# A change to a kernel

A Trainium2 kernel in raw Bass for eight cores. Each change is traced through the code before it is run; then its result is given, and at the end why.

## The inputs

From the reference program:

~~~python
kernel_name = 'mk_prb_d1_jaxref_1024_f3efc2'
def setup_inputs(seed: int = 0):
    np.random.seed(seed)
    _w = jnp.asarray
    def _L0_attn_setup():
        import jax, jax.numpy as jnp
        import numpy as np
        NUM_HEADS = 16
        DIM = 1024
        HARMONICS = 32
        B, L = (2, 2048)
        def holo_linear(x, basis, phase, amp):
            resonance = jnp.einsum('bli,hi->blh', x, basis)
            w = amp * jnp.cos(phase)
            return jnp.einsum('blh,oh->blo', resonance, w)
        key = jax.random.key(seed)
        ks = jax.random.split(key, 13)
        two_pi = 2.0 * np.pi
        def make_proj(k0, k1):
            basis = jax.random.normal(k0, (HARMONICS, DIM), dtype=jnp.float32)
            basis = basis / jnp.linalg.norm(basis, axis=1, keepdims=True)
            phase = jax.random.normal(k1, (DIM, HARMONICS), dtype=jnp.float32) * two_pi
            amp = jnp.ones((DIM, HARMONICS), dtype=jnp.float32) / HARMONICS
            return (basis, phase, amp)
        x = jax.random.normal(ks[0], (B, L, DIM), dtype=jnp.float32)
        bq, pq, aq = make_proj(ks[1], ks[2])
        bk, pk, ak = make_proj(ks[3], ks[4])
        bv, pv, av = make_proj(ks[5], ks[6])
        bo, po, ao = make_proj(ks[7], ks[8])
        return {'x': x, 'basis_q': bq, 'phase_q': pq, 'amp_q': aq, 'basis_k': bk, 'phase_k': pk, 'amp_k': ak, 'basis_v': bv, 'phase_v': pv, 'amp_v': av, 'basis_o': bo, 'phase_o': po, 'amp_o': ao}
    _L0_attn_in = _L0_attn_setup()
    def _L0_ffn_setup():
        import jax, jax.numpy as jnp
        import numpy as np
        B, S, D = (1, 2048, 1024)
        E, K, F = (8, 2, 1408)
        NS = 2
        SCALE = 2.5
        def _swiglu_mlp(x, wg, wu, wd):
            return jax.nn.silu(x @ wg) * (x @ wu) @ wd
        key = jax.random.key(seed)
        ks = jax.random.split(key, 8)
        s = 0.02
        return {'hidden_states': jax.random.normal(ks[0], (B, S, D), jnp.float32), 'gate_w': jax.random.normal(ks[1], (E, D), jnp.float32) * s, 'w_gate': jax.random.normal(ks[2], (E, D, F), jnp.float32) * s, 'w_up': jax.random.normal(ks[3], (E, D, F), jnp.float32) * s, 'w_down': jax.random.normal(ks[4], (E, F, D), jnp.float32) * s, 'sw_gate': jax.random.normal(ks[5], (D, F * NS), jnp.float32) * s, 'sw_up': jax.random.normal(ks[6], (D, F * NS), jnp.float32) * s, 'sw_down': jax.random.normal(ks[7], (F * NS, D), jnp.float32) * s}
    _L0_ffn_in = _L0_ffn_setup()
    _d = {
        "L0_attn_x": _L0_attn_in["x"],
        "L0_attn_basis_q": _L0_attn_in["basis_q"],
        "L0_attn_phase_q": _L0_attn_in["phase_q"],
        "L0_attn_amp_q": _L0_attn_in["amp_q"],
        "L0_attn_basis_k": _L0_attn_in["basis_k"],
        "L0_attn_phase_k": _L0_attn_in["phase_k"],
        "L0_attn_amp_k": _L0_attn_in["amp_k"],
        "L0_attn_basis_v": _L0_attn_in["basis_v"],
        "L0_attn_phase_v": _L0_attn_in["phase_v"],
        "L0_attn_amp_v": _L0_attn_in["amp_v"],
        "L0_attn_basis_o": _L0_attn_in["basis_o"],
        "L0_attn_phase_o": _L0_attn_in["phase_o"],
        "L0_attn_amp_o": _L0_attn_in["amp_o"],
        "L0_ffn_gate_w": _L0_ffn_in["gate_w"],
        "L0_ffn_w_gate": _L0_ffn_in["w_gate"],
        "L0_ffn_w_up": _L0_ffn_in["w_up"],
        "L0_ffn_w_down": _L0_ffn_in["w_down"],
        "L0_ffn_sw_gate": _L0_ffn_in["sw_gate"],
        "L0_ffn_sw_up": _L0_ffn_in["sw_up"],
        "L0_ffn_sw_down": _L0_ffn_in["sw_down"],
    }
    _x0 = _d["L0_attn_x"]
    _d["L0_attn_x"] = jax.random.normal(jax.random.fold_in(jax.random.key(seed), 1), (8, 2048, 1024), dtype=_x0.dtype)
    del _x0
    return _d
~~~

## The kernel

This version passes the check below. Parts that the changes do not touch are left out, as marked.

~~~python
import numpy as np
from contextlib import ExitStack
import concourse.bass as bass
import concourse.mybir as mybir
from concourse.bass_utils import run_bass_kernel_spmd
F32 = mybir.dt.float32
BF16 = mybir.dt.bfloat16
I32 = mybir.dt.int32
AF = mybir.ActivationFunctionType
ALU = mybir.AluOpType
AX = mybir.AxisListType.X
T = 2048
D = 1024
NC8 = 8
NT = 16
NTG = 4
NHEAD = 16
HARM = 32
E = 8
NFM = 11
NMOE = E * NFM
NFS = 22
NHID = NMOE + NFS
GSZ = 4
BIG = 100.0
EPS_LN = 1e-5
TWO_PI = 6.283185307179586
HALF_PI = 1.5707963267948966
INV_2PI = 1.0 / TWO_PI
PI_LO = 3.1415925
FBLK = ((0, 512), (512, 512), (1024, 384))
MT = NT
WPIECES = ((0, 1), (2, 3), (4,), (5,))
NG = NHEAD // 4
STEPS = [(qb, g, kc, pr) for qb in range(NTG) for g in range(NG)
         for kc in range(NT) for pr in range(2)]
NSTEP = len(STEPS)
NUNIT = NFS * NTG
FILL0, FILL1 = 30, 500
WDA = 8
def blocks_done(s):
    return max(0, min(4 * NUNIT, (s + 1 - FILL0) * 4 * NUNIT // (FILL1 - FILL0)))
def units_at(s, part):
    return [q // 4 for q in range(blocks_done(s - 1), blocks_done(s)) if q % 4 == part]
C_BQ, C_BK, C_BV, C_BO, C_GW, C_PH, C_AM, NPAR = 0, 256, 512, 768, 1024, 1088, 2112, 3136
SEM_NAMES = (
# ... lines 47 to 52 left out
    "t_st", "a_exp", "t_pv", "v_pv", "v_rn", "t_ro", "a_ro",
    "dws0", "dws1", "dwd", "t_xg", "a_th", "v_h", "t_xu", "v_gl",
    "dxa", "dxb", "t_dn", "v_o", "doa", "dob",
    "t_g", "t_u", "t_gt", "t_x0", "t_x1", "t_y", "a_si", "a_x0", "a_x1", "a_y",
    "v_g", "v_gt", "v_y", "d_g0", "g_scd", "dwe0", "dwe1",
) + tuple(f"d_g1_{e}" for e in range(8)) + tuple(f"d_sc_{e}" for e in range(8))
def build_nc():
    nc = bass.Bass("TRN2", target_bir_lowering=False)
    x_h = nc.dram_tensor("x", [T, D], F32, kind="ExternalInput")
    par_h = nc.dram_tensor("par", [128, NPAR], F32, kind="ExternalInput")
    w_gate_h = nc.dram_tensor("w_gate", [E, D, 1408], F32, kind="ExternalInput")
    w_up_h = nc.dram_tensor("w_up", [E, D, 1408], F32, kind="ExternalInput")
    w_down_h = nc.dram_tensor("w_down", [E, 1408, D], F32, kind="ExternalInput")
    sw_gate_h = nc.dram_tensor("sw_gate", [D, 2816], F32, kind="ExternalInput")
    sw_up_h = nc.dram_tensor("sw_up", [D, 2816], F32, kind="ExternalInput")
    sw_down_h = nc.dram_tensor("sw_down", [2816, D], F32, kind="ExternalInput")
    out_h = nc.dram_tensor("out", [T, D], F32, kind="ExternalOutput")
    xn_d = nc.dram_tensor("xn_d", [T, D], BF16, kind="Internal")
    list_d = nc.dram_tensor("list_d", [128 * 128, 2], F32, kind="Internal")
    def sb(name, shape, dtype, stack, side=None):
        if side is None:
            return stack.enter_context(nc.sbuf_tensor(name, shape, dtype))
        return stack.enter_context(nc.sbuf_tensor(name, shape, dtype, side=side))
    def pt(name, shape, dtype, stack):
        return stack.enter_context(nc.psum_tensor(name, shape, dtype))
# ... lines 78 to 87 left out
    list_sb = sb("list_sb", [128, 256], F32, so)
    tok_idx = sb("tok_idx", [128, 128], I32, so)
    ntile = sb("ntile", [128, 8], I32, so)
    w_bd = sb("w_bd", [128, D], BF16, so)
    reso4 = sb("reso4", [128, T], BF16, so)
    st1 = ExitStack()
    sb("scratch_gap", [128, 2 * T], BF16, st1)
    w_bf = sb("w_bf", [128, 4 * 256], BF16, st1)
    w_am = sb("w_am", [32, 512], BF16, st1)
    basq = sb("basq", [128, NC8 * HARM], BF16, st1)
# ... lines 98 to 150 left out
    g_all = sb("g_all", [128, NFS * T], BF16, st_g)
# ... lines 152 to 170 left out
    hg = [sb(f"hg{b}", [128, 512], F32, st_a) for b in range(2)]
# ... lines 172 to 174 left out
    p_f = [pt(f"p_f{b}", [128, 512], F32, st2p) for b in range(2)]
# ... lines 176 to 184 left out
    st4.close()
    st_g.close()
    st5 = ExitStack()
    xg0 = sb("xg0", [128, D], BF16, st5)
    xg1 = [sb(f"xg1_{b}", [128, D], BF16, st5) for b in range(2)]
    xgT0 = [sb(f"xgT0_{b}", [128, D], BF16, st5) for b in range(2)]
    xgT1 = [sb(f"xgT1_{b}", [128, D], BF16, st5) for b in range(2)]
    silu = [sb(f"silu{b}", [128, 512], BF16, st5) for b in range(2)]
    g_tm = [sb(f"g_tm{b}", [128, 1408], BF16, st5) for b in range(2)]
    gT = [sb(f"gT{b}", [128, 1408], BF16, st5) for b in range(2)]
    y_sb = [sb(f"y_sb{b}", [128, D], F32, st5) for b in range(2)]
    weg, weu, wed = [], [], []
    for b in range(2):
        side = "right" if b == 0 else None
        weg.append(sb(f"weg{b}", [128, NC8 * 1408], BF16, st5, side=side))
        weu.append(sb(f"weu{b}", [128, NC8 * 1408], BF16, st5, side=side))
        wed.append(sb(f"wed{b}", [128, NFM * D], BF16, st5))
    st5p = ExitStack()
    p_g = [pt(f"p_g{b}", [128, 512], F32, st5p) for b in range(2)]
    p_u = [pt(f"p_u{b}", [128, 512], F32, st5p) for b in range(2)]
    p_y = [pt(f"p_y{b}", [128, 512], F32, st5p) for b in range(2)]
    p_gt = pt("p_gt", [128, 1024], BF16, st5p)
    p_xt = pt("p_xt", [128, 1024], BF16, st5p)
    st5p.close()
    st5.close()
    so.close()
    def v3(th):
        return th.ap().rearrange("p (i e) -> p i e", e=8)
    def b3(th16):
        return bass.AP(th16, 0, [[16, 128], [1, 16], [0, 8]])
    def fm(th, c, tg):
        return th[:, c * T + tg * 512: c * T + tg * 512 + 512]
    def expert_tiles(eng, count, tile, rest):
        def go(t):
            tile(t)
            if t + 1 < MT:
                with eng.If_cmp(count, t + 1, "IS_GT"):
                    go(t + 1)
                with eng.Else():
                    rest(t + 1)
            else:
                rest(MT)
        go(0)
    def tile_counts(eng):
        regs = [eng.alloc_register(f"nt{e}_{eng.engine.name}") for e in range(E)]
        for e in range(E):
            eng.reg_load(regs[e], ntile[0:1, e:e + 1])
        return regs
    def slot_col(th, e, t, w=1):
        return th[:, (e * MT + t) * w:(e * MT + t + 1) * w]
    def weight_piece(e, j):
        b = e % 2
        if j < 4:
            dst, src = (weg[b], w_gate_h) if j < 2 else (weu[b], w_up_h)
            c0 = (j % 2) * 4
            return (dst.ap()[:, c0 * 1408:(c0 + 4) * 1408].rearrange("p (c f) -> p c f", c=4),
                    src[e, c0 * 128:(c0 + 4) * 128, :].rearrange("(c p) f -> p c f", p=128))
        f0, f1 = (0, 6) if j == 4 else (6, NFM)
        return (wed[b].ap()[:, f0 * D:f1 * D].rearrange("p (c f) -> p c f", c=f1 - f0),
                w_down_h[e, f0 * 128:f1 * 128, :].rearrange("(c p) f -> p c f", p=128))
    def wd_chunk(f):
        return (wd_a, f * D) if f < WDA else (wd_b, (f - WDA) * D)
    def tensor_program(te, S):
# ... lines 248 to 334 left out
        def scores(s):
            qb, g, kc, pr = STEPS[s]
            if s >= 2:
                te.wait_ge(S["a_exp"], s - 1)
            for j in range(2):
                r0 = 32 * (2 * pr + j)
                mm = te.matmul(p_s[pr][:, j * 512:(j + 1) * 512],
                               resk4[r0:r0 + 32, kc * 128:(kc + 1) * 128],
                               qp[r0:r0 + 32, g * T + qb * 512:g * T + qb * 512 + 512],
                               start=True, stop=True)
            mm.then_inc(S["t_st"], 1)
# ... lines 346 to 361 left out
        def gate_up_block(q):
# ... lines 363 to 370 left out
            elif part == 2 and m >= 1:
                te.wait_ge(S["v_gl"], m)
            ws = ws_g if part < 2 else ws_u
            for c in range(4 * (part % 2), 4 * (part % 2) + 4):
# ... lines 375 to 397 left out
        for tg in range(NTG):
# ... lines 399 to 407 left out
            mm.then_inc(S["t_ro"], 1)
        te.wait_ge(S["dwd"], 16)
        for i in range(NT):
            if i >= 2:
                te.wait_ge(S["v_o"], i - 1)
            for f in range(NFS):
                if i == 0 and f == WDA:
                    te.wait_ge(S["dwd"], 48)
                wd, off = wd_chunk(f)
                for half in range(2):
                    te.matmul(p_o[i % 2][:, half * 512:half * 512 + 512],
                              g_all[:, f * T + i * 128:f * T + i * 128 + 128],
                              wd[:, off + half * 512:off + half * 512 + 512],
                              start=(f == 0), stop=False)
            if i % 4 == 0:
                te.wait_ge(S["a_ro"], i // 4 + 1)
            for half in range(2):
                mm = te.matmul(p_o[i % 2][:, half * 512:half * 512 + 512],
                               reso4[:, i * 128:(i + 1) * 128],
                               w_bd[:, half * 512:half * 512 + 512], start=False, stop=True)
            mm.then_inc(S["t_dn"], 1)
        counts = tile_counts(te)
        te.wait_ge(S["v_o"], NT)
        def x_transposes(bank, src, done):
            for c in range(NC8):
                mm = te.transpose(bank[:, c * 128:(c + 1) * 128], src[:, c * 128:(c + 1) * 128],
                                  ident_bf[:])
            mm.then_inc(done, 1)
        te.wait_ge(S["d_g0"], 16)
        x_transposes(p_gt, xg0, S["t_x0"])
        for e in range(E):
            b = e % 2
            k0 = e * MT
            def tile(t):
                k = k0 + t
                if t == 0:
                    te.wait_ge(S["dwe0"] if b == 0 else S["dwe1"], 96 * (e // 2 + 1))
                    te.wait_ge(S["a_x0"], e + 1)
                    xT = xgT0[b]
                else:
                    te.wait_ge(S["a_x1"], 15 * e + t)
                    xT = xgT1[t % 2]
                def gate_up(blk):
                    n = 3 * k + blk
                    f0, fn = FBLK[blk]
                    if n >= 2:
                        te.wait_ge(S["a_si"], max(n - 1, 3 * k0))
                    for c in range(NC8):
                        mm = te.matmul(p_g[n % 2][:, 0:fn], xT[:, c * 128:(c + 1) * 128],
                                       weg[b][:, c * 1408 + f0:c * 1408 + f0 + fn],
                                       start=(c == 0), stop=(c == NC8 - 1))
                    mm.then_inc(S["t_g"], 1)
                    if n >= 2:
                        te.wait_ge(S["v_g"], max(n - 1, 3 * k0))
                    for c in range(NC8):
                        mm = te.matmul(p_u[n % 2][:, 0:fn], xT[:, c * 128:(c + 1) * 128],
                                       weu[b][:, c * 1408 + f0:c * 1408 + f0 + fn],
                                       start=(c == 0), stop=(c == NC8 - 1))
                    mm.then_inc(S["t_u"], 1)
                def g_transposes(blk, bank):
                    te.wait_ge(S["v_g"], 3 * k + blk + 1)
                    f0, fn = FBLK[blk]
                    for q in range(fn // 128):
                        mm = te.transpose(bank[:, q * 128:(q + 1) * 128],
                                          g_tm[k % 2][:, f0 + q * 128:f0 + (q + 1) * 128],
                                          ident_bf[:])
                    mm.then_inc(S["t_gt"], 1)
                def down(lo, hi):
                    for f in range(lo, hi):
                        for half in range(2):
                            mm = te.matmul(p_y[half][:, :], gT[k % 2][:, f * 128:(f + 1) * 128],
                                           wed[b][:, f * D + half * 512:f * D + half * 512 + 512],
                                           start=(f == 0), stop=(f == NFM - 1))
                            if f == NFM - 1:
                                mm.then_inc(S["t_y"], 1)
                gate_up(0)
                gate_up(1)
                if k >= 1:
                    te.wait_ge(S["v_gt"], 3 * k)
                if t >= 1:
                    te.wait_ge(S["a_x0"], min(e + 2, E))
                g_transposes(0, p_gt)
                gate_up(2)
                if k >= 1:
                    te.wait_ge(S["a_x1"], 15 * e + t)
                g_transposes(1, p_xt)
                te.wait_ge(S["v_gt"], 3 * k + 1)
                if k >= 1:
                    te.wait_ge(S["a_y"], k)
                    te.wait_ge(S["v_y"], k)
                down(0, 4)
                g_transposes(2, p_gt)
                te.wait_ge(S["v_gt"], 3 * k + 2)
                down(4, 8)
                if t + 1 < MT:
                    te.wait_ge(S[f"d_g1_{e}"], 16 * (t + 1))
                    x_transposes(p_xt, xg1[(t + 1) % 2], S["t_x1"])
                te.wait_ge(S["v_gt"], 3 * k + 3)
                if t == 0 and e + 1 < E:
                    te.wait_ge(S["d_g0"], 16 * (e + 2))
                    x_transposes(p_gt, xg0, S["t_x0"])
                down(8, NFM)
            def rest(n):
                te.wait_ge(S["t_y"], 2 * (k0 + n))
                if n < MT:
                    te.sem_inc(S["t_g"], 3 * (MT - n))
                    te.sem_inc(S["t_u"], 3 * (MT - n))
                    te.sem_inc(S["t_gt"], 3 * (MT - n))
                    te.sem_inc(S["t_y"], 2 * (MT - n))
                if n < MT - 1:
                    te.sem_inc(S["t_x1"], MT - 1 - n)
            expert_tiles(te, counts[e], tile, rest)
    def vector_program(v, S):
        own = 0
        def chain(inst):
            nonlocal own
            own += 1
            inst.then_inc(S["v_self"], 1)
# ... lines 526 to 532 left out
        def stats(i):
            b = i % 2
            v.wait_ge(S[f"dx{i % 4}"], 16 * (i // 4 + 1))
            chain(v.bn_stats(bst[b][:, 0:6], x_tm[i % 4][:, 0:512]))
            chain(v.bn_stats(bst[b][:, 6:12], x_tm[i % 4][:, 512:1024]))
            v.wait_ge(S["v_self"], own)
            v.bn_aggr(mv[b][:], bst[b][:]).then_inc(S["v_bn"], 1)
        def rstd_nbias(i):
            b = i % 2
            v.wait_ge(S["a_sd"], i + 1)
            if i >= 2:
                v.wait_ge(S["a_xn"], i - 1)
            chain(v.reciprocal(rstd[b][:], std[b][:]))
            v.wait_ge(S["v_self"], own)
            v.tensor_scalar(nbias[b][:], mv[b][:, 0:1], rstd[b][:], -1.0, ALU.mult,
                            ALU.mult).then_inc(S["v_nb"], 1)
        v.wait_ge(S["d_par"], 16)
        P = par[:, C_PH:C_PH + 1024]
# ... lines 551 to 567 left out
        v.tensor_scalar(cw_t[:], cw_t[:], PI_LO, -PI_LO, ALU.min,
                        ALU.max).then_inc(S["v_cwred"], 1)
        def col(c0, n):
            return par[:, c0:c0 + NC8 * n].rearrange("p (c h) -> p c h", c=NC8)
# ... lines 572 to 575 left out
        for dst, c0 in ((bask4, C_BK), (baso4, C_BO)):
# ... lines 577 to 582 left out
        v.tensor_copy(rhs_v[:, :, 8:16],
                      gwd.ap().rearrange("p (c h) -> p c h", c=NC8)).then_inc(S["v_params"], 1)
        v.wait_ge(S["a_sin"], 1)
        v.tensor_tensor(w_bf[:], cw_f[:], par[:, C_AM:C_AM + 1024],
                        ALU.mult).then_inc(S["v_w"], 1)
        stats(0)
        rstd_nbias(0)
# ... lines 590 to 597 left out
        def logits_out(i):
            v.wait_ge(S["t_g8"], i + 1)
            v.tensor_reduce(lg_all[:, i * 8:(i + 1) * 8],
                            bass.AP(p_g8[i % 2], 0, [[512, 128], [1, 8], [8, 2]]), AX, ALU.add)
            v.tensor_copy(resv[:, i * HARM:(i + 1) * HARM],
                          p_g8[i % 2][:, 16:48]).then_inc(S["v_lg"], 1)
        def project_out(tg):
            v.wait_ge(S["t_k"], tg + 1)
            v.tensor_copy(resk4[:, tg * 512:(tg + 1) * 512], p_q[0][:, :]).then_inc(S["v_k"], 1)
            for g in (0, 2):
                v.wait_ge(S["t_qp"], 4 * tg + g + 1)
                v.tensor_copy(qp[:, g * T + tg * 512:g * T + tg * 512 + 512],
                              p_q[0][:, :]).then_inc(S["v_qp"], 1)
            v.wait_ge(S["v_k"], tg + 1)
            chain(v.tensor_reduce(colmax[:, 4 + tg:5 + tg], resk4[:, tg * 512:(tg + 1) * 512], AX,
                                  ALU.max, apply_absolute_value=True))
        def q_max(tg):
            v.wait_ge(S["a_qp"], 2 * (tg + 1))
            v.wait_ge(S["v_qp"], 2 * (tg + 1))
            chain(v.tensor_reduce(
                colmax[:, tg:tg + 1],
                bass.AP(qp, tg * 512, [[NG * T, 128], [T, NG], [1, 512]]),
                mybir.AxisListType.XY, ALU.max, apply_absolute_value=True))
# ... lines 621 to 647 left out
        v.tensor_reduce(cm2[:], colmax.ap().rearrange("p (k t) -> p k t", k=2), AX,
                        ALU.max).then_inc(S["v_cm"], 1)
        v.wait_ge(S["t_cm"], 1)
        chain(v.tensor_reduce(mrow[:, 0:2], p_g8[0][0:1, 0:256].rearrange("p (k t) -> p k t", k=2),
                              AX, ALU.max))
        v.wait_ge(S["v_self"], own)
        v.tensor_tensor(mval[:], mrow[:, 0:1], mrow[:, 1:2], ALU.mult).then_inc(S["v_mval"], 1)
        v.wait_ge(S["t_bb"], 1)
        v.tensor_single_scalar(bias128[:], p_g8[0][:, 256:257], -4.0,
                               ALU.mult).then_inc(S["v_bias"], 1)
        v.wait_ge(S["v_lg"], NT)
        chain(v.tensor_reduce(m16[:], v3(lg_all), AX, ALU.max))
# ... lines 660 to 717 left out
        v.tensor_tensor(slot_ent.ap().rearrange("p (i e w) -> p i e w", e=8, w=2)[:, :, :, 1],
                        v3(comb_all), b3(rw16), ALU.mult).then_inc(S["v_comb"], 1)
        v.wait_ge(S["t_rk"], 2)
        chain(v.tensor_copy(rank[:], p_f[0][:, 0:128]))
# ... lines 722 to 731 left out
        chain(v.tensor_tensor(rank[:], rank[:], spos[:], ALU.subtract))
        v.tensor_single_scalar(ntile[:], nrow_i[:], 1, ALU.max).then_inc(S["v_nt"], 1)
        v.wait_ge(S["v_self"], own)
        chain(v.tensor_tensor(rank[:], rank[:], msk[:], ALU.mult))
# ... lines 736 to 750 left out
        def swish(m):
            b = m % 2
            v.wait_ge(S["a_th"], m + 1)
            if m >= 2:
                v.wait_ge(S["v_gl"], m - 1)
            v.scalar_tensor_tensor(hg[b][:], th[b][:], 1.0, p_f[0][:, :], ALU.add,
                                   ALU.mult).then_inc(S["v_h"], 1)
        def swiglu(m):
            b, f, tg = m % 2, m // NTG, m % NTG
            v.wait_ge(S["t_xu"], m + 1)
            v.wait_ge(S["v_h"], m + 1)
            v.scalar_tensor_tensor(g_all[:, f * T + tg * 512:f * T + tg * 512 + 512], hg[b][:],
                                   0.5, p_f[1][:, :], ALU.mult,
                                   ALU.mult).then_inc(S["v_gl"], 1)
        def take_pair(n, pr):
            r0 = 64 * pr
            v.wait_ge(S["t_pv"], 32 * n + 31 + pr)
            if n >= 1:
                v.wait_ge(S["v_rn"], n)
            v.tensor_copy(r_sb[r0:r0 + 64, :], p_pv[pr][r0:r0 + 64, :]).then_inc(S["v_pv"], 1)
            v.tensor_copy(z_sb[r0:r0 + 64, :],
                          p_pv[pr][64 - r0:128 - r0, :]).then_inc(S["v_pv"], 1)
        def invert(n, part):
            v.wait_ge(S["v_pv"], 4 * n + 4)
            if n >= 1:
                v.wait_ge(S["v_rn"], n)
            chain(v.reciprocal(rz[:, part * 128:part * 128 + 128],
                               z_sb[:, part * 128:part * 128 + 128]))
        def normalise(n):
            qb, g = n // NG, n % NG
            v.wait_ge(S["v_self"], own)
            v.wait_ge(S["t_pv"], 32 * n + 32)
            v.tensor_tensor(qp[:, g * T + qb * 512:g * T + qb * 512 + 512], r_sb[:], rz[:],
                            ALU.mult).then_inc(S["v_rn"], 1)
        v.wait_ge(S["dxn0"], 128)
        v.wait_ge(S["dxn1"], 128)
# ... lines 787 to 803 left out
        for i in range(NT):
            b = i % 2
            v.wait_ge(S["dxa"] if b == 0 else S["dxb"], 16 * (i // 2 + 1))
            if i >= 2:
                v.wait_ge(S["doa"] if b == 0 else S["dob"], 16 * (i // 2))
            v.wait_ge(S["t_dn"], i + 1)
            v.tensor_tensor(o4[b][:], x4[b][:], p_o[b][:, :], ALU.add).then_inc(S["v_o"], 1)
        counts = tile_counts(v)
        for e in range(E):
            k0 = e * MT
            def tile(t):
                k = k0 + t
                def glu(blk):
                    n = 3 * k + blk
                    f0, fn = FBLK[blk]
                    v.wait_ge(S["t_u"], n + 1)
                    v.wait_ge(S["a_si"], n + 1)
                    if blk == 0 and k >= 2:
                        v.wait_ge(S["t_gt"], max(3 * (k - 1), 3 * k0))
                    v.scalar_tensor_tensor(g_tm[k % 2][:, f0:f0 + fn], silu[n % 2][:, 0:fn],
                                           list_sb[:, 2 * k + 1:2 * k + 2],
                                           p_u[n % 2][:, 0:fn],
                                           ALU.mult, ALU.mult).then_inc(S["v_g"], 1)
                def g_copy(blk, bank):
                    f0, fn = FBLK[blk]
                    v.wait_ge(S["t_gt"], 3 * k + blk + 1)
                    if blk == 0 and k >= 2:
                        v.wait_ge(S["t_y"], max(2 * (k - 1), 2 * k0))
                    v.tensor_copy(gT[k % 2][:, f0:f0 + fn], bank[:, 0:fn]).then_inc(S["v_gt"], 1)
                glu(0)
                glu(1)
                g_copy(0, p_gt)
                glu(2)
                g_copy(1, p_xt)
                g_copy(2, p_gt)
                v.wait_ge(S["t_y"], 2 * k + 2)
                if t >= 2:
                    v.wait_ge(S[f"d_sc_{e}"], 16 * (t - 1))
                elif e >= 1:
                    v.wait_ge(S["g_scd"], e)
                v.tensor_copy(y_sb[k % 2][:, 512:1024], p_y[1][:, :]).then_inc(S["v_y"], 1)
            def rest(n):
                v.wait_ge(S["v_y"], k0 + n)
                if n < MT:
                    v.sem_inc(S["v_g"], 3 * (MT - n))
                    v.sem_inc(S["v_gt"], 3 * (MT - n))
                    v.sem_inc(S["v_y"], MT - n)
            expert_tiles(v, counts[e], tile, rest)
    def scalar_program(s, S):
        s.dma_start(par[:, :], par_h[:, :]).then_inc(S["d_par"], 16)
        s.wait_ge(S["v_cwred"], 1)
        s.activation(cw_f[:], cw_t[:], AF.Sin, scale=-1.0).then_inc(S["a_sin"], 1)
        def evict(i):
            b = i % 2
            s.wait_ge(S["t_th"], i + 1)
            s.activation(xnh_fm.ap().rearrange("p (c t) -> p c t", c=NC8)
                         [:, :, i * 128:(i + 1) * 128],
                         p_th[b].ap().rearrange("p (c t) -> p c t", c=NC8),
                         AF.Copy).then_inc(S["a_fm"], 1)
            s.wait_ge(S["t_tl"], i + 1)
            if i >= 2:
                s.wait_ge(S["t_g8"], i - 1)
            s.activation(xnl_t[b][:], p_tl[b][:, :], AF.Copy).then_inc(S["a_xl"], 1)
        def project_out(tg):
            s.wait_ge(S["t_rq"], tg + 1)
            if tg >= 2:
                s.wait_ge(S["t_qp"], 4 * (tg - 1))
            s.activation(resq[tg % 2][:], p_q[1][0:HARM, :], AF.Copy).then_inc(S["a_rq"], 1)
            for g in (1, 3):
                s.wait_ge(S["t_qp"], 4 * tg + g + 1)
                s.activation(qp[:, g * T + tg * 512:g * T + tg * 512 + 512], p_q[1][:, :],
                             AF.Copy).then_inc(S["a_qp"], 1)
        def std_dev(i):
            s.wait_ge(S["v_bn"], i + 1)
            if i >= 2:
                s.wait_ge(S["v_nb"], i - 1)
            s.activation(std[i % 2][:], mv[i % 2][:, 1:2], AF.Sqrt,
                         bias=epsln[:]).then_inc(S["a_sd"], 1)
# ... lines 882 to 913 left out
        for tg in range(NTG):
# ... lines 915 to 917 left out
        s.wait_ge(S["v_nt"], 1)
        counts = tile_counts(s)
        s.wait_ge(S["v_o"], NT)
        s.wait_ge(S["t_x0"], 1)
        s.activation(xgT0[0][:], p_gt[:, :], AF.Copy).then_inc(S["a_x0"], 1)
        for e in range(E):
            k0 = e * MT
            def tile(t):
                k = k0 + t
                for blk, (f0, fn) in enumerate(FBLK):
                    n = 3 * k + blk
                    s.wait_ge(S["t_g"], n + 1)
                    if n >= 2:
                        s.wait_ge(S["v_g"], max(n - 1, 3 * k0))
                    s.activation(silu[n % 2][:, 0:fn], p_g[n % 2][:, 0:fn],
                                 AF.Silu).then_inc(S["a_si"], 1)
                if t + 1 < MT:
                    s.wait_ge(S["t_x1"], 15 * e + t + 1)
                    if k >= 1:
                        s.wait_ge(S["t_u"], 3 * k)
                    s.activation(xgT1[(t + 1) % 2][:], p_xt[:, :], AF.Copy).then_inc(S["a_x1"], 1)
                if t == 0 and e + 1 < E:
                    s.wait_ge(S["t_x0"], e + 2)
                    s.activation(xgT0[(e + 1) % 2][:], p_gt[:, :], AF.Copy).then_inc(S["a_x0"], 1)
                s.wait_ge(S["t_y"], 2 * k + 1)
                if t >= 2:
                    s.wait_ge(S[f"d_sc_{e}"], 16 * (t - 1))
                elif e >= 1:
                    s.wait_ge(S["g_scd"], e)
                s.activation(y_sb[k % 2][:, 0:512], p_y[0][:, :], AF.Copy).then_inc(S["a_y"], 1)
            def rest(n):
                s.wait_ge(S["a_y"], k0 + n)
                if n < MT:
                    s.sem_inc(S["a_si"], 3 * (MT - n))
                    s.sem_inc(S["a_y"], MT - n)
                if n < MT - 1:
                    s.sem_inc(S["a_x1"], MT - 1 - n)
            expert_tiles(s, counts[e], tile, rest)
    def gpsimd_program(g, S):
        g.iota(iota2d[:, :], [[1, 128]], channel_multiplier=-1,
               allow_small_or_imprecise_dtypes=True).then_inc(S["g_iota"], 1)
# ... lines 959 to 964 left out
        def load_pair(p):
            b = p % 2
            for ws, src in ((ws_g[b], sw_gate_h), (ws_u[b], sw_up_h)):
                g.dma_start(ws.ap().rearrange("p (c f) -> p c f", c=NC8),
                            src[:, p * 256:(p + 1) * 256].rearrange("(c p) f -> p c f", p=128)
                            ).then_inc(S[f"dws{b}"], 16)
        def load_down(dst, f0, f1):
            g.dma_start(dst.rearrange("p (c f) -> p c f", c=f1 - f0),
                        sw_down_h[f0 * 128:f1 * 128, :].rearrange("(c p) f -> p c f", p=128)
                        ).then_inc(S["dwd"], 16)
        def scatter_slots(j0, j1):
            for j in range(j0, j1):
                g.indirect_dma_start(list_d[:, :],
                                     bass.IndirectOffsetOnAxis(ap=slot_addr[:, j:j + 1], axis=0),
                                     slot_ent[:, 2 * j:2 * j + 2], None).then_inc(S["d_ls"], 16)
        load_pair(0)
        load_pair(1)
# ... lines 982 to 984 left out
        scatter_slots(0, 32)
        for p in range(2, NFS // 2):
            g.wait_ge(S["t_xu"], 8 * (p - 1))
            load_pair(p)
            if p < 5:
                scatter_slots(32 * (p - 1), 32 * p)
        g.wait_ge(S["t_xu"], NUNIT)
        load_down(wd_b[:, 0:7 * D], WDA, WDA + 7)
        load_down(wd_b[:, 7 * D:14 * D], WDA + 7, NFS)
        g.wait_ge(S["v_rn"], NTG * NG)
        g.wait_ge(S["t_ro"], NTG)
        for j in range(4):
            dst, src = weight_piece(0, j)
            g.dma_start(dst, src).then_inc(S["dwe0"], 16)
        g.wait_ge(S["t_dn"], NT)
        g.wait_ge(S["v_idx"], 1)
        g.wait_ge(S["dxn0"], 128)
        g.wait_ge(S["dxn1"], 128)
        g.indirect_dma_start(xg0[:, :], None, xn_d[:, :],
                             bass.IndirectOffsetOnAxis(ap=slot_col(tok_idx, 0, 0), axis=0)
                             ).then_inc(S["d_g0"], 16)
        for j in (4, 5):
            dst, src = weight_piece(0, j)
            g.dma_start(dst, src).then_inc(S["dwe0"], 16)
        counts = tile_counts(g)
        g.wait_ge(S["v_o"], NT)
        g.wait_ge(S["doa"], 128)
        g.wait_ge(S["dob"], 128)
        for e in range(E):
            k0 = e * MT
            landed = S["dwe1"] if e % 2 == 0 else S["dwe0"]
            def load_next(t):
                if e + 1 < E:
                    for j in WPIECES[t]:
                        dst, src = weight_piece(e + 1, j)
                        g.dma_start(dst, src).then_inc(landed, 16)
            def tile(t):
                k = k0 + t
                if t + 1 < MT:
                    if k >= 1:
                        g.wait_ge(S["t_x1"], 15 * e + max(t - 1, 0))
                    g.indirect_dma_start(
                        xg1[(t + 1) % 2][:, :], None, xn_d[:, :],
                        bass.IndirectOffsetOnAxis(ap=slot_col(tok_idx, e, t + 1), axis=0)
                    ).then_inc(S[f"d_g1_{e}"], 16)
                if t == 0 and e + 1 < E:
                    g.wait_ge(S["t_x0"], e + 1)
                    g.indirect_dma_start(
                        xg0[:, :], None, xn_d[:, :],
                        bass.IndirectOffsetOnAxis(ap=slot_col(tok_idx, e + 1, 0), axis=0)
                    ).then_inc(S["d_g0"], 16)
                if t == 0 and e >= 1:
                    g.wait_ge(S["t_y"], 2 * k0)
                if t < len(WPIECES):
                    load_next(t)
                g.wait_ge(S["a_y"], k + 1)
                g.wait_ge(S["v_y"], k + 1)
                if t >= 1:
                    g.wait_ge(S[f"d_sc_{e}"], 16 * t)
                g.indirect_dma_start(
                    out_h[:, :], bass.IndirectOffsetOnAxis(ap=slot_col(tok_idx, e, t), axis=0),
                    y_sb[k % 2][:, :], None, compute_op=ALU.add).then_inc(S[f"d_sc_{e}"], 16)
            def rest(n):
                for t in range(n, len(WPIECES)):
                    load_next(t)
                g.wait_ge(S[f"d_sc_{e}"], 16 * n)
                g.sem_inc(S["g_scd"], 1)
            expert_tiles(g, counts[e], tile, rest)
    def sync_program(sy, S):
        for i in range(4):
            sy.dma_start(x_tm[i][:, :], x_h[i * 128:(i + 1) * 128, :]).then_inc(S[f"dx{i}"], 16)
        for i in range(NT):
            sy.wait_ge(S["v_xnh"], i + 1)
            sy.dma_start(xn_d[i * 128:(i + 1) * 128, :], xnh_tm[i % 2][:, :]
                         ).then_inc(S[f"dxn{i % 2}"], 16)
            if i + 4 < NT:
                sy.wait_ge(S["a_xn"], i + 1)
                sy.dma_start(x_tm[i % 4][:, :], x_h[(i + 4) * 128:(i + 5) * 128, :]
                             ).then_inc(S[f"dx{i % 4}"], 16)
        sy.wait_ge(S["d_ls"], 128 * 16)
        sy.dma_start(list_sb[:, :], list_d.ap().rearrange("(p r) w -> p (r w)", p=128)
                     ).then_inc(S["d_list"], 16)
        sy.wait_ge(S["t_xu"], NUNIT)
        for i in range(2):
            sy.dma_start(x4[i][:, :], x_h[i * 128:(i + 1) * 128, :]
                         ).then_inc(S["dxa"] if i == 0 else S["dxb"], 16)
        for i in range(NT):
            b = i % 2
            sy.wait_ge(S["v_o"], i + 1)
            if i + 2 < NT:
                sy.dma_start(x4[b][:, :], x_h[(i + 2) * 128:(i + 3) * 128, :]
                             ).then_inc(S["dxa"] if b == 0 else S["dxb"], 16)
            sy.dma_start(out_h[i * 128:(i + 1) * 128, :], o4[b][:, :]
                         ).then_inc(S["doa"] if b == 0 else S["dob"], 16)
        sy.wait_ge(S["doa"], 16 * (NT // 2))
        sy.wait_ge(S["dob"], 16 * (NT // 2))
    with ExitStack() as st_sem:
        S = {nm: st_sem.enter_context(nc.semaphore(nm)) for nm in SEM_NAMES}
# ... lines 1083 to 1089 left out
_NC_CACHE = None
def kernel(**inputs):
    global _NC_CACHE
    if _NC_CACHE is None:
        _NC_CACHE = build_nc()
# ... lines 1095 to 1104 left out
    def f32(name):
        return np.asarray(inputs["L0_attn_" + name], dtype=np.float32)
    def chunked(a, n):
        return a.reshape(NC8, 128, n).transpose(1, 0, 2).reshape(128, NC8 * n)
    def quarters(a):
        return a.reshape(4, 256, HARM).transpose(0, 2, 1).reshape(128, 256)
# ... lines 1111 to 1124 left out
~~~

## The check

Each version is built for the chip and then run in the instruction-level simulator with its race detector on. The run must end, and the outputs must be finite and agree with the reference within bounds. A version can fail by a data race, a semaphore race, a deadlock, NaN or inf, wrong values, a read of memory that it has not written, or a refusal by the build. The simulator fills memory that was never written with NaN and refuses most reads of bytes that still belong to an earlier tile.

## Change 1, to the kernel above

~~~diff
--- before.py
+++ after.py
@@ -30,6 +30,7 @@
 PI_LO = 3.1415925
 FBLK = ((0, 512), (512, 512), (1024, 384))
 MT = NT
+NEAR = 5
 WPIECES = ((0, 1), (2, 3), (4,), (5,))
 NG = NHEAD // 4
 STEPS = [(qb, g, kc, pr) for qb in range(NTG) for g in range(NG)
@@ -54,8 +55,9 @@
     "dws0", "dws1", "dwd", "t_xg", "a_th", "v_h", "t_xu", "v_gl",
     "dxa", "dxb", "t_dn", "v_o", "doa", "dob",
     "t_g", "t_u", "t_gt", "t_x0", "t_x1", "t_y", "a_si", "a_x0", "a_x1", "a_y",
-    "v_g", "v_gt", "v_y", "d_g0", "g_scd", "dwe0", "dwe1",
-) + tuple(f"d_g1_{e}" for e in range(8)) + tuple(f"d_sc_{e}" for e in range(8))
+    "v_g", "v_gt", "v_y", "d_g00", "d_g01", "d_g1", "d_g2", "g_scd",
+    "dwg0", "dwg1", "dwu0", "dwu1", "dwd0", "dwd1",
+) + tuple(f"d_gr{b}_{e}" for b in range(2) for e in range(8)) + tuple(f"d_sc_{e}" for e in range(8))
 def build_nc():
     nc = bass.Bass("TRN2", target_bir_lowering=False)
     x_h = nc.dram_tensor("x", [T, D], F32, kind="ExternalInput")
@@ -91,7 +93,6 @@
     w_bd = sb("w_bd", [128, D], BF16, so)
     reso4 = sb("reso4", [128, T], BF16, so)
     st1 = ExitStack()
-    sb("scratch_gap", [128, 2 * T], BF16, st1)
     w_bf = sb("w_bf", [128, 4 * 256], BF16, st1)
     w_am = sb("w_am", [32, 512], BF16, st1)
     basq = sb("basq", [128, NC8 * HARM], BF16, st1)
@@ -185,20 +186,21 @@
     st4.close()
     st_g.close()
     st5 = ExitStack()
-    xg0 = sb("xg0", [128, D], BF16, st5)
-    xg1 = [sb(f"xg1_{b}", [128, D], BF16, st5) for b in range(2)]
+    wed = [sb("wed0", [128, NFM * D], BF16, st5)]
+    xg0 = [sb(f"xg0_{b}", [128, D], BF16, st5) for b in range(2)]
+    xgn = [None] + [sb(f"xgn{b}", [128, D], BF16, st5) for b in (1, 2)]
+    xgr = [sb(f"xgr{b}", [128, D], BF16, st5) for b in range(2)]
     xgT0 = [sb(f"xgT0_{b}", [128, D], BF16, st5) for b in range(2)]
     xgT1 = [sb(f"xgT1_{b}", [128, D], BF16, st5) for b in range(2)]
     silu = [sb(f"silu{b}", [128, 512], BF16, st5) for b in range(2)]
     g_tm = [sb(f"g_tm{b}", [128, 1408], BF16, st5) for b in range(2)]
     gT = [sb(f"gT{b}", [128, 1408], BF16, st5) for b in range(2)]
     y_sb = [sb(f"y_sb{b}", [128, D], F32, st5) for b in range(2)]
-    weg, weu, wed = [], [], []
-    for b in range(2):
-        side = "right" if b == 0 else None
-        weg.append(sb(f"weg{b}", [128, NC8 * 1408], BF16, st5, side=side))
-        weu.append(sb(f"weu{b}", [128, NC8 * 1408], BF16, st5, side=side))
-        wed.append(sb(f"wed{b}", [128, NFM * D], BF16, st5))
+    weg = [sb("weg0", [128, NC8 * 1408], BF16, st5, side="right")]
+    weu = [sb("weu0", [128, NC8 * 1408], BF16, st5, side="right")]
+    weg.append(sb("weg1", [128, NC8 * 1408], BF16, st5))
+    weu.append(sb("weu1", [128, NC8 * 1408], BF16, st5))
+    wed.append(sb("wed1", [128, NFM * D], BF16, st5))
     st5p = ExitStack()
     p_g = [pt(f"p_g{b}", [128, 512], F32, st5p) for b in range(2)]
     p_u = [pt(f"p_u{b}", [128, 512], F32, st5p) for b in range(2)]
@@ -214,17 +216,44 @@
         return bass.AP(th16, 0, [[16, 128], [1, 16], [0, 8]])
     def fm(th, c, tg):
         return th[:, c * T + tg * 512: c * T + tg * 512 + 512]
-    def expert_tiles(eng, count, tile, rest):
-        def go(t):
+    def expert_tiles(eng, e, count, tile, rest):
+        def at(mark):
+            return f"{eng.engine.name}_e{e}_{mark}"
+        tile(0)
+        for t in range(1, NEAR):
+            eng.br_cmp(count, t, at(f"t{t}"), at(f"r{t}"), "IS_GT")
+            nc.switch_bb(at(f"t{t}"))
             tile(t)
-            if t + 1 < MT:
-                with eng.If_cmp(count, t + 1, "IS_GT"):
-                    go(t + 1)
-                with eng.Else():
-                    rest(t + 1)
-            else:
-                rest(MT)
-        go(0)
+        eng.br_cmp(count, NEAR, at("far"), at(f"r{NEAR}"), "IS_GT")
+        for n in (NEAR, NEAR - 1):
+            nc.switch_bb(at(f"r{n}"))
+            rest(n)
+            eng.br(at("join"))
+        nc.switch_bb(at("join"))
+        def far_tiles():
+            for n in range(1, NEAR - 1):
+                nc.switch_bb(at(f"r{n}"))
+                rest(n)
+                eng.br(at("join"))
+            nc.switch_bb(at("far"))
+            for t in range(NEAR, MT):
+                tile(t)
+                if t + 1 < MT:
+                    eng.br_cmp(count, t + 1, at(f"t{t + 1}"), at(f"r{t + 1}"), "IS_GT")
+                    nc.switch_bb(at(f"t{t + 1}"))
+            rest(MT)
+            eng.br(at("join"))
+            for n in range(NEAR + 1, MT):
+                nc.switch_bb(at(f"r{n}"))
+                rest(n)
+                eng.br(at("join"))
+        return far_tiles
+    def far_tail(eng, far):
+        done = f"{eng.engine.name}_end"
+        eng.br(done)
+        for far_tiles in far:
+            far_tiles()
+        nc.switch_bb(done)
     def tile_counts(eng):
         regs = [eng.alloc_register(f"nt{e}_{eng.engine.name}") for e in range(E)]
         for e in range(E):
@@ -416,7 +445,7 @@
                 wd, off = wd_chunk(f)
                 for half in range(2):
                     te.matmul(p_o[i % 2][:, half * 512:half * 512 + 512],
-                              g_all[:, f * T + i * 128:f * T + i * 128 + 128],
+                              g_all[:, (i * NFS + f) * 128:(i * NFS + f + 1) * 128],
                               wd[:, off + half * 512:off + half * 512 + 512],
                               start=(f == 0), stop=False)
             if i % 4 == 0:
@@ -433,15 +462,16 @@
                 mm = te.transpose(bank[:, c * 128:(c + 1) * 128], src[:, c * 128:(c + 1) * 128],
                                   ident_bf[:])
             mm.then_inc(done, 1)
-        te.wait_ge(S["d_g0"], 16)
-        x_transposes(p_gt, xg0, S["t_x0"])
+        te.wait_ge(S["d_g00"], 16)
+        x_transposes(p_gt, xg0[0], S["t_x0"])
+        far = []
         for e in range(E):
             b = e % 2
             k0 = e * MT
-            def tile(t):
+            def tile(t, e=e, k0=k0, b=b):
                 k = k0 + t
                 if t == 0:
-                    te.wait_ge(S["dwe0"] if b == 0 else S["dwe1"], 96 * (e // 2 + 1))
+                    te.wait_ge(S[f"dwg{b}"], 32 * (e // 2 + 1))
                     te.wait_ge(S["a_x0"], e + 1)
                     xT = xgT0[b]
                 else:
@@ -459,6 +489,8 @@
                     mm.then_inc(S["t_g"], 1)
                     if n >= 2:
                         te.wait_ge(S["v_g"], max(n - 1, 3 * k0))
+                    if t == 0 and blk == 0:
+                        te.wait_ge(S[f"dwu{b}"], 32 * (e // 2 + 1))
                     for c in range(NC8):
                         mm = te.matmul(p_u[n % 2][:, 0:fn], xT[:, c * 128:(c + 1) * 128],
                                        weu[b][:, c * 1408 + f0:c * 1408 + f0 + fn],
@@ -495,19 +527,25 @@
                 if k >= 1:
                     te.wait_ge(S["a_y"], k)
                     te.wait_ge(S["v_y"], k)
+                if t == 0:
+                    te.wait_ge(S[f"dwd{b}"], 32 * (e // 2 + 1))
                 down(0, 4)
                 g_transposes(2, p_gt)
                 te.wait_ge(S["v_gt"], 3 * k + 2)
                 down(4, 8)
                 if t + 1 < MT:
-                    te.wait_ge(S[f"d_g1_{e}"], 16 * (t + 1))
-                    x_transposes(p_xt, xg1[(t + 1) % 2], S["t_x1"])
+                    if t < 2:
+                        te.wait_ge(S[f"d_g{t + 1}"], 16 * (e + 1))
+                        x_transposes(p_xt, xgn[t + 1], S["t_x1"])
+                    else:
+                        te.wait_ge(S[f"d_gr{(t + 1) % 2}_{e}"], 16 * (t // 2))
+                        x_transposes(p_xt, xgr[(t + 1) % 2], S["t_x1"])
                 te.wait_ge(S["v_gt"], 3 * k + 3)
                 if t == 0 and e + 1 < E:
-                    te.wait_ge(S["d_g0"], 16 * (e + 2))
-                    x_transposes(p_gt, xg0, S["t_x0"])
+                    te.wait_ge(S[f"d_g0{(e + 1) % 2}"], 16 * ((e + 1) // 2 + 1))
+                    x_transposes(p_gt, xg0[(e + 1) % 2], S["t_x0"])
                 down(8, NFM)
-            def rest(n):
+            def rest(n, e=e, k0=k0):
                 te.wait_ge(S["t_y"], 2 * (k0 + n))
                 if n < MT:
                     te.sem_inc(S["t_g"], 3 * (MT - n))
@@ -516,7 +554,8 @@
                     te.sem_inc(S["t_y"], 2 * (MT - n))
                 if n < MT - 1:
                     te.sem_inc(S["t_x1"], MT - 1 - n)
-            expert_tiles(te, counts[e], tile, rest)
+            far.append(expert_tiles(te, e, counts[e], tile, rest))
+        far_tail(te, far)
     def vector_program(v, S):
         own = 0
         def chain(inst):
@@ -759,9 +798,11 @@
             b, f, tg = m % 2, m // NTG, m % NTG
             v.wait_ge(S["t_xu"], m + 1)
             v.wait_ge(S["v_h"], m + 1)
-            v.scalar_tensor_tensor(g_all[:, f * T + tg * 512:f * T + tg * 512 + 512], hg[b][:],
-                                   0.5, p_f[1][:, :], ALU.mult,
-                                   ALU.mult).then_inc(S["v_gl"], 1)
+            v.scalar_tensor_tensor(
+                bass.AP(g_all, (4 * tg * NFS + f) * 128, [[NFS * T, 128], [NFS * 128, 4], [1, 128]]),
+                hg[b].ap().rearrange("p (i t) -> p i t", i=4), 0.5,
+                p_f[1].ap().rearrange("p (i t) -> p i t", i=4), ALU.mult,
+                ALU.mult).then_inc(S["v_gl"], 1)
         def take_pair(n, pr):
             r0 = 64 * pr
             v.wait_ge(S["t_pv"], 32 * n + 31 + pr)
@@ -809,9 +850,10 @@
             v.wait_ge(S["t_dn"], i + 1)
             v.tensor_tensor(o4[b][:], x4[b][:], p_o[b][:, :], ALU.add).then_inc(S["v_o"], 1)
         counts = tile_counts(v)
+        far = []
         for e in range(E):
             k0 = e * MT
-            def tile(t):
+            def tile(t, e=e, k0=k0):
                 k = k0 + t
                 def glu(blk):
                     n = 3 * k + blk
@@ -842,13 +884,14 @@
                 elif e >= 1:
                     v.wait_ge(S["g_scd"], e)
                 v.tensor_copy(y_sb[k % 2][:, 512:1024], p_y[1][:, :]).then_inc(S["v_y"], 1)
-            def rest(n):
+            def rest(n, e=e, k0=k0):
                 v.wait_ge(S["v_y"], k0 + n)
                 if n < MT:
                     v.sem_inc(S["v_g"], 3 * (MT - n))
                     v.sem_inc(S["v_gt"], 3 * (MT - n))
                     v.sem_inc(S["v_y"], MT - n)
-            expert_tiles(v, counts[e], tile, rest)
+            far.append(expert_tiles(v, e, counts[e], tile, rest))
+        far_tail(v, far)
     def scalar_program(s, S):
         s.dma_start(par[:, :], par_h[:, :]).then_inc(S["d_par"], 16)
         s.wait_ge(S["v_cwred"], 1)
@@ -920,9 +963,10 @@
         s.wait_ge(S["v_o"], NT)
         s.wait_ge(S["t_x0"], 1)
         s.activation(xgT0[0][:], p_gt[:, :], AF.Copy).then_inc(S["a_x0"], 1)
+        far = []
         for e in range(E):
             k0 = e * MT
-            def tile(t):
+            def tile(t, e=e, k0=k0):
                 k = k0 + t
                 for blk, (f0, fn) in enumerate(FBLK):
                     n = 3 * k + blk
@@ -945,14 +989,15 @@
                 elif e >= 1:
                     s.wait_ge(S["g_scd"], e)
                 s.activation(y_sb[k % 2][:, 0:512], p_y[0][:, :], AF.Copy).then_inc(S["a_y"], 1)
-            def rest(n):
+            def rest(n, e=e, k0=k0):
                 s.wait_ge(S["a_y"], k0 + n)
                 if n < MT:
                     s.sem_inc(S["a_si"], 3 * (MT - n))
                     s.sem_inc(S["a_y"], MT - n)
                 if n < MT - 1:
                     s.sem_inc(S["a_x1"], MT - 1 - n)
-            expert_tiles(s, counts[e], tile, rest)
+            far.append(expert_tiles(s, e, counts[e], tile, rest))
+        far_tail(s, far)
     def gpsimd_program(g, S):
         g.iota(iota2d[:, :], [[1, 128]], channel_multiplier=-1,
                allow_small_or_imprecise_dtypes=True).then_inc(S["g_iota"], 1)
@@ -991,48 +1036,50 @@
         g.wait_ge(S["t_xu"], NUNIT)
         load_down(wd_b[:, 0:7 * D], WDA, WDA + 7)
         load_down(wd_b[:, 7 * D:14 * D], WDA + 7, NFS)
+        def load_piece(e, j):
+            dst, src = weight_piece(e, j)
+            g.dma_start(dst, src).then_inc(S[f"dw{'gguudd'[2 * (j // 2)]}{e % 2}"], 16)
+        def gather(dst, e, t, done):
+            g.indirect_dma_start(dst[:, :], None, xn_d[:, :],
+                                 bass.IndirectOffsetOnAxis(ap=slot_col(tok_idx, e, t), axis=0)
+                                 ).then_inc(S[done], 16)
         g.wait_ge(S["v_rn"], NTG * NG)
         g.wait_ge(S["t_ro"], NTG)
         for j in range(4):
-            dst, src = weight_piece(0, j)
-            g.dma_start(dst, src).then_inc(S["dwe0"], 16)
-        g.wait_ge(S["t_dn"], NT)
+            load_piece(0, j)
+        g.wait_ge(S["t_dn"], 4)
+        for j in (4, 5):
+            load_piece(0, j)
+        g.wait_ge(S["t_dn"], 8)
         g.wait_ge(S["v_idx"], 1)
         g.wait_ge(S["dxn0"], 128)
         g.wait_ge(S["dxn1"], 128)
-        g.indirect_dma_start(xg0[:, :], None, xn_d[:, :],
-                             bass.IndirectOffsetOnAxis(ap=slot_col(tok_idx, 0, 0), axis=0)
-                             ).then_inc(S["d_g0"], 16)
-        for j in (4, 5):
-            dst, src = weight_piece(0, j)
-            g.dma_start(dst, src).then_inc(S["dwe0"], 16)
+        gather(xg0[0], 0, 0, "d_g00")
+        gather(xgn[1], 0, 1, "d_g1")
+        gather(xgn[2], 0, 2, "d_g2")
+        gather(xg0[1], 1, 0, "d_g01")
         counts = tile_counts(g)
         g.wait_ge(S["v_o"], NT)
         g.wait_ge(S["doa"], 128)
         g.wait_ge(S["dob"], 128)
+        far = []
         for e in range(E):
             k0 = e * MT
-            landed = S["dwe1"] if e % 2 == 0 else S["dwe0"]
-            def load_next(t):
+            def load_next(t, e=e):
                 if e + 1 < E:
                     for j in WPIECES[t]:
-                        dst, src = weight_piece(e + 1, j)
-                        g.dma_start(dst, src).then_inc(landed, 16)
-            def tile(t):
+                        load_piece(e + 1, j)
+            def tile(t, e=e, k0=k0, load_next=load_next):
                 k = k0 + t
-                if t + 1 < MT:
-                    if k >= 1:
-                        g.wait_ge(S["t_x1"], 15 * e + max(t - 1, 0))
-                    g.indirect_dma_start(
-                        xg1[(t + 1) % 2][:, :], None, xn_d[:, :],
-                        bass.IndirectOffsetOnAxis(ap=slot_col(tok_idx, e, t + 1), axis=0)
-                    ).then_inc(S[f"d_g1_{e}"], 16)
-                if t == 0 and e + 1 < E:
+                if t == 0 and e + 2 < E:
                     g.wait_ge(S["t_x0"], e + 1)
-                    g.indirect_dma_start(
-                        xg0[:, :], None, xn_d[:, :],
-                        bass.IndirectOffsetOnAxis(ap=slot_col(tok_idx, e + 1, 0), axis=0)
-                    ).then_inc(S["d_g0"], 16)
+                    gather(xg0[e % 2], e + 2, 0, f"d_g0{e % 2}")
+                if t in (1, 2) and e + 1 < E:
+                    g.wait_ge(S["t_x1"], 15 * e + t)
+                    gather(xgn[t], e + 1, t, f"d_g{t}")
+                if 1 <= t and t + 2 < MT:
+                    g.wait_ge(S["t_x1"], 15 * e + (t if t >= 3 else 0))
+                    gather(xgr[t % 2], e, t + 2, f"d_gr{t % 2}_{e}")
                 if t == 0 and e >= 1:
                     g.wait_ge(S["t_y"], 2 * k0)
                 if t < len(WPIECES):
@@ -1044,12 +1091,22 @@
                 g.indirect_dma_start(
                     out_h[:, :], bass.IndirectOffsetOnAxis(ap=slot_col(tok_idx, e, t), axis=0),
                     y_sb[k % 2][:, :], None, compute_op=ALU.add).then_inc(S[f"d_sc_{e}"], 16)
-            def rest(n):
+            def rest(n, e=e, k0=k0, load_next=load_next):
                 for t in range(n, len(WPIECES)):
                     load_next(t)
+                if n <= 2 and e + 1 < E:
+                    g.wait_ge(S["t_x1"], 15 * (e + 1))
+                    for t in range(n, 3):
+                        g.wait_ge(S[f"d_g{t}"], 16 * (e + 1))
+                        gather(xgn[t], e + 1, t, f"d_g{t}")
+                for b in range(2):
+                    ahead = len([t for t in range(1, n) if t + 2 < MT and t % 2 == b])
+                    if ahead:
+                        g.wait_ge(S[f"d_gr{b}_{e}"], 16 * ahead)
                 g.wait_ge(S[f"d_sc_{e}"], 16 * n)
                 g.sem_inc(S["g_scd"], 1)
-            expert_tiles(g, counts[e], tile, rest)
+            far.append(expert_tiles(g, e, counts[e], tile, rest))
+        far_tail(g, far)
     def sync_program(sy, S):
         for i in range(4):
             sy.dma_start(x_tm[i][:, :], x_h[i * 128:(i + 1) * 128, :]).then_inc(S[f"dx{i}"], 16)
~~~

### Trace

1. Hunks in order.
- `NEAR = 5`; semaphores `d_g0`, `dwe*`, `d_g1_e` give way to `d_g00`, `d_g01`, `d_g1`, `d_g2`, `dwg/dwu/dwd{0,1}`, `d_gr{b}_{e}`.
- `scratch_gap` (8 KiB per partition) leaves `st1`.
- `st5`: `wed0` first (22528 B), then `xg0`×2, `xgn`×2, `xgr`×2 (2048 B each); six gather buffers instead of three.
- `expert_tiles` becomes named blocks with `br_cmp`; `far_tail` emits rare blocks after a branch to `_end`.
- `g_all` goes token-tile major in the reader (TensorE) and the writer (`swiglu`).
- TensorE: split weight waits, new gather waits and sources.
- All engines: closures bind `e`, `k0`.
- GpSimd: `wed0` load at `t_dn>=4`, four gathers at `t_dn>=8`, new gathers in `tile` and `rest`.

2. Control flow. Count 1 to 3: branch to `r1..r3`, emitted in `far_tiles` (`range(1, NEAR-1)`). Count 4, 5: `r4`, `r5` near. Count above 5: `far`, tiles 5..15, exits `r6..r15` or `rest(MT)`. Every label targeted is defined and every `rest` branches to `join`. Late-run closures use `e`, `k0`, `b`, `load_next`, all bound by default arguments. How the builder orders blocks is not printed.

3. `g_all` indices. The writer starts at `(4*tg*NFS + f)*128` with step `NFS*128`, count 4, so tile i = 4tg+q lands at `(i*NFS+f)*128`, which the reader quotes. Last: i=15, f=21 ends at 352·128 = 45056 = NFS·T. Dim 0 steps one row, `NFS*T`. One PSUM input, `p_f[1]`. Reader and writer agree.

4. Overlay of `st5` on `g_all`. Each token tile takes 22·256 = 5632 B. `wed0` = 22528 B = tiles 0..3, whose reads end with `mm.then_inc(S["t_dn"], 1)` at 4; the load waits `t_dn>=4`. Gathers into `xg0[0]`, `xg0[1]`, `xgn[1]`, `xgn[2]` cover 22528..30720 B = tiles 4 and 5, under `t_dn>=8`. This fits if `st5` starts at the `g_all` base. Lines 98 to 184, which fix that and the effect of dropping `scratch_gap`, are left out. Growth is 6 KiB; the total cannot be formed.

5. Weight semaphores. `'gguudd'[2*(j//2)]`: j=0,1 → index 0 `g`; j=2,3 → index 2 `u`; j=4,5 → index 4 `d`. Two DMAs each, 32 per expert per parity; TensorE waits `32*(e//2+1)`, the full pair. Expert e+2's loads on the same semaphore are issued in expert e+1 after `t_y >= 2*k0`, later than TensorE's waits for e. `dwd` (shared) is distinct from `dwd0/1`. Counts close.

6. `xg0`. At e, t=0 the gather for e+2 overwrites `xg0[e%2]` after `t_x0>=e+1`; increment e+1 is the transposes of expert e's tile 0 from that buffer. TensorE at e=0 waits `d_g01>=16` (prologue), e=1 waits `d_g00>=32` (issued at e=0), e=6 waits `d_g01>=64` (prologue, e=1,3,5). The earlier DMA on each semaphore was waited by TensorE before the `t_x0` increment that GpSimd waits on. Ordered.

7. `xgn[1]`. TensorE transposes it in tile 0 after `d_g1>=16(e+1)`, bringing `t_x1` to 15e+1. GpSimd refills it in tile 1 after `t_x1>=15e+1`, or in `rest(1)`. `xgn[2]`: read in tile 1 (`t_x1`=15e+2), refilled in tile 2 or in `rest(n<=2)` after `t_x1>=15(e+1)` and `d_g2>=16(e+1)`. With count 1, TensorE never waits `d_g2` for e, so GpSimd's own wait covers the write after write. One increment of 16 per expert on each.

8. Does `t_x1>=15(e+1)` in GpSimd's `rest` arrive? With n tiles run, real increments are n, and TensorE's `rest` adds `MT-1-n` after `t_y>=2(k0+n)`: total 15. That needs nothing from GpSimd's `rest`; `g_scd` is needed only by expert e+1. No cycle. The `sem_inc` follows the wait on the last matmul, so the value implies the reads are over.

9. `xgr` counts. Gathers: t=1 → `xgr[1]` slot 3, `d_gr1`=16; t=2 → `xgr[0]` slot 4, `d_gr0`=16; t=3 → `xgr[1]` slot 5, 32; last t=13 → slot 15, `d_gr1`=112. TensorE: t=2 waits `d_gr1>=16`, t=3 `d_gr0>=16`, t=4 `d_gr1>=32`, t=14 `d_gr1>=112`. Each needed gather is issued in GpSimd tile t-1, which runs whenever TensorE tile t runs. Matches.

10. Write after read on `xgr`. At t=3 the gather waits `t_x1>=15e+3`, the transposes of TensorE tile 2 that read `xgr[1]`. At t=4 it waits 15e+4, tile 3's read of `xgr[0]`. At t=1, 2 the wait is 15e, the whole previous expert. An unread gather (count 2: slot 3 fetched, never transposed) is drained by `ahead` in `rest` before the next expert's gather into the same buffer: n=2 gives b=1, 16; n=5 gives 32 and 32.

11. Can a `d_gr` wait be met by mixed increments? The Trainium skill, DMA: Bandwidth & Descriptors, warns that two DMAs in flight on one semaphore can fill each other's count. The t=3 gather is issued only after `t_x1>=15e+3`, which follows TensorE's wait `d_gr1>=16`. One DMA in flight per semaphore.

12. First writes into `xgr` against `g_all` reads: e=0, t=1, after `v_o>=NT`. The removed `g.wait_ge(S["t_dn"], NT)` is still implied for loop work by `v_o>=16`, since VectorE waits `t_dn>=i+1`. `load_next(0)` for `weg1` is after it too.

13. Gather indices. Slot columns read reach (e+1, 2) and (e, t+2), beyond the count. The old code already fetched slot t+1 beyond the count; `tok_idx` is written in left-out lines, so content for slots two ahead is not shown. `v_idx>=1` still precedes the first gather. Such rows are transposed at most and never multiplied into an output.

14. GpSimd ordering against deadlock at tile 1: waits `t_x1>=15e+1` from TensorE tile 0, which needs `d_g1` issued an expert earlier, and `dwd{b}` issued in expert e-1 tile 2, 3 or `rest`. At tile t≥3 it waits TensorE tile t-1's transposes, which need `a_y`, `v_y` at k-1 and thus `d_sc` from GpSimd tile t-4 or earlier. All are issued before.

15. `p_gt` in the prologue: `x_transposes(p_gt, xg0[0])` still stands behind `te.wait_ge(S["v_o"], NT)`. `dwu` wait sits before the first `weu` matmul, `dwd` wait before `down(0, 4)`.

16. Weighing. The printed semaphore counts agree on every path and no cycle appears. The remaining risks lie in unprinted placement: the early writes over `st4`/`st_g` memory and the layout shift from `scratch_gap`, and the builder's handling of named blocks. The riskiest new access is the `wed0` load over `g_all` tiles 0..3 while TensorE still reads later tiles, closed by `g.wait_ge(S["t_dn"], 4)` with the exact 22528 B match. The version should pass; a data race from the overlay is the likeliest failure otherwise.

Verdict before the run: it passes the check (chance of passing: 62 in 100).

### Result

The version passed the check. It also gave the right result on a Trainium2 chip.

## Why change 1 passed

A near version failed with a semaphore race:

~~~text
SemaphoreRace: PE (I-7644) waits for semaphore $195 d_gr_0 >= 16, which can be met by Pool (I-31898) (incremented it to 16) and also by Pool (I-31912) (incremented it to 32): on hardware the wait may pass after either.
~~~

From that version to this one:

~~~diff
--- before.py
+++ after.py
@@ -58,5 +58,5 @@
     "v_g", "v_gt", "v_y", "d_g00", "d_g01", "d_g1", "d_g2", "g_scd",
     "dwg0", "dwg1", "dwu0", "dwu1", "dwd0", "dwd1",
-) + tuple(f"d_gr_{e}" for e in range(8)) + tuple(f"d_sc_{e}" for e in range(8))
+) + tuple(f"d_gr{b}_{e}" for b in range(2) for e in range(8)) + tuple(f"d_sc_{e}" for e in range(8))
 def build_nc():
     nc = bass.Bass("TRN2", target_bir_lowering=False)
@@ -539,5 +539,5 @@
                         x_transposes(p_xt, xgn[t + 1], S["t_x1"])
                     else:
-                        te.wait_ge(S[f"d_gr_{e}"], 16 * (t - 1))
+                        te.wait_ge(S[f"d_gr{(t + 1) % 2}_{e}"], 16 * (t // 2))
                         x_transposes(p_xt, xgr[(t + 1) % 2], S["t_x1"])
                 te.wait_ge(S["v_gt"], 3 * k + 3)
@@ -1080,5 +1080,5 @@
                 if 1 <= t and t + 2 < MT:
                     g.wait_ge(S["t_x1"], 15 * e + (t if t >= 3 else 0))
-                    gather(xgr[t % 2], e, t + 2, f"d_gr_{e}")
+                    gather(xgr[t % 2], e, t + 2, f"d_gr{t % 2}_{e}")
                 if t == 0 and e >= 1:
                     g.wait_ge(S["t_y"], 2 * k0)
@@ -1100,7 +1100,8 @@
                         g.wait_ge(S[f"d_g{t}"], 16 * (e + 1))
                         gather(xgn[t], e + 1, t, f"d_g{t}")
-                ahead = min(n - 1, MT - 3)
-                if ahead >= 1:
-                    g.wait_ge(S[f"d_gr_{e}"], 16 * ahead)
+                for b in range(2):
+                    ahead = len([t for t in range(1, n) if t + 2 < MT and t % 2 == b])
+                    if ahead:
+                        g.wait_ge(S[f"d_gr{b}_{e}"], 16 * ahead)
                 g.wait_ge(S[f"d_sc_{e}"], 16 * n)
                 g.sem_inc(S["g_scd"], 1)
~~~

The most exposed place is the pair of gathers into `xgr` that GpSimd issues in tiles 1 and 2. Both stand behind `g.wait_ge(S["t_x1"], 15 * e + (t if t >= 3 else 0))`, which is 15e for both, and no line between them waits for the first gather to land. TensorE's wait for slot 3 is not ordered before the tile 2 gather either.

In the near version both incremented `d_gr_{e}`, and TensorE tile 2 waited `16 * (t - 1)` = 16. The message names `d_gr_0 >= 16`, met by Pool (I-31898) at 16 or Pool (I-31912) at 32. These are the two gathers for expert 0, since only the gathers into `xgr` increment that semaphore and these are its first two. The rule comes from the Trainium skill, DMA: Bandwidth & Descriptors: two DMAs in flight on one semaphore can fill each other's count. The message agrees with it.

The passing version keeps both gathers in flight but gives each buffer its own semaphore, through `gather(xgr[t % 2], e, t + 2, f"d_gr{t % 2}_{e}")` and `16 * (t // 2)`. The next gather on `d_gr1_{e}` comes at t=3, after `t_x1` reaches 15e+3. That increment comes from TensorE tile 2's transposes, which follow its wait for 16. The loop over `b` in `rest` drains each semaphore to its own count.

The trace in hindsight. Step 11 decided it, on the counts of steps 9 and 10: each `d_gr{b}_{e}` has one gather in flight. Step 14 holds: TensorE tile t-1 waits `a_y`, `v_y` at its own k, raised by the copies of tile t-2, whose `d_sc` wait is `16 * (t - 3)`, the scatters up to GpSimd tile t-4. It leaves out that from expert 1 on the copies of tiles 0 and 1 wait `g_scd` instead, which GpSimd raises in `rest` of the expert before, so its conclusion stands. Steps 2, 4 and 13 rested on unprinted matter: block order in the builder, placement over `g_all`, contents of `tok_idx`. The passing run settles those for these inputs.

To carry over. When a change moves prefetch gathers further ahead into alternating buffers, list the DMAs that can be in flight together on each semaphore. Unless the consumer waits for their total, check that the next DMA on a semaphore is issued only after a wait that follows the consumer's wait for the previous one, or after a wait that shows that the previous one has landed.
